# A change to a kernel

A Trainium2 kernel in raw Bass. Each change is traced through the code before it is run; then its result is given, and at the end why.

## The inputs

From the reference program:

~~~python
kernel_name = 'mk_gps_d2_gnn_r8_4cd7da'
~~~

The reference program's inputs, by name, type and shape:

~~~text
x: float32 [1024, 512]
src: int32 [33792]
dst: int32 [33792]
edge_attr_64: float32 [33792, 64]
L0_gnn_Wq: float32 [512, 512]
L0_gnn_bq: float32 [512]
L0_gnn_Wk: float32 [512, 512]
L0_gnn_bk: float32 [512]
L0_gnn_Wv: float32 [512, 512]
L0_gnn_bv: float32 [512]
L0_mix_w_qkv: float32 [512, 1536]
L0_mix_w_out: float32 [512, 512]
L0_mix_b_out: float32 [512]
L0_ffn_switch_w: float32 [16, 512]
L0_ffn_switch_b: float32 [16]
L0_ffn_expert_w: float32 [16, 512, 512]
L0_ffn_expert_b: float32 [16, 512]
L1_gnn_u: float32 [1, 16]
L1_gnn_W1: float32 [576, 1024]
L1_gnn_b1: float32 [1024]
L1_gnn_W2: float32 [1024, 512]
L1_gnn_b2: float32 [512]
L1_mix_base_centers: float32 [8, 16, 64]
L1_mix_center_deltas: float32 [8, 16, 64]
L1_mix_log_scales: float32 [8, 16]
L1_mix_log_amps: float32 [8, 16]
L1_mix_movement_scale_param: float32 [1]
L1_mix_temperature: float32 [1]
L1_mix_qkv_w: float32 [1536, 512]
L1_mix_out_w: float32 [512, 512]
L1_ffn_router_w: float32 [64, 512]
L1_ffn_w1: float32 [256, 512]
L1_ffn_b1: float32 [256]
L1_ffn_w2: float32 [512, 256]
L1_ffn_b2: float32 [512]
~~~

## The kernel

This version passes the check below. Parts that the changes do not touch are left out, as marked.

~~~python
from contextlib import ExitStack
import numpy as np
import concourse.bass as bass
from concourse import mybir
F32 = mybir.dt.float32
F32R = mybir.dt.float32r
I32 = mybir.dt.int32
BF16 = mybir.dt.bfloat16
U32 = mybir.dt.uint32
U16 = mybir.dt.uint16
ALU = mybir.AluOpType
ACT = mybir.ActivationFunctionType
AX = mybir.AxisListType.X
P = 128
N = 1024
D = 512
T = N // P
C = D // P
HALF = N // 2
TH = T // 2
EDGES = 33792
EK = 8
CHUNK = P * EK
NCH = EDGES // CHUNK
EA = 64
SCATTERS = EDGES // P
BATCH = 12
EXPERTS = 16
CAP = int(1.2 * N / EXPERTS)
SLOTS = EXPERTS * CAP
WRING = 6
E2 = 64
CAP2 = 512
HID = 1024
FFN = 256
HEADS = 8
PAIRS = HEADS // 2
HD = D // HEADS
SPLATS = 16
KROWS = 3 * SPLATS
MROWS = KROWS + 2
EPS = 1e-5
NEG = -1000000.0
BIG = 3.0e38
ATT_SCALE = float(1.0 / np.sqrt(np.float32(D)))
MIX_SCALE = 1.0 / float(np.sqrt(HD)) / N
K_ID, K_TRI, K_IOTA, K_ONE = 0, 128, 256, 384
K_TOK, K_REV16, K_REV64, K_LOQ, K_LOK, K_LO8, K_CUP, K_CDN, K_NHI = 512, 520, 536, 600, 601, 602, 610, 643, 676
K_COLS = 684
# ... lines 50 to 65 left out
    return t
def plan_jobs():
    jobs = []
    turn = [0]
    def add(*name, bank=None):
        if bank is None:
            bank = turn[0] % 8
            turn[0] += 1
        jobs.append((name, bank))
    add("span", bank=7)
    add("spanT", bank=7)
    for t in range(T):
        add("xT", 0, t, bank=t % 4)
    for m in range(C):
        add("G", m, bank=4 + m)
    for m in range(C):
        add("GK", m)
    add("VK")
    for m in range(C):
        add("M", m)
    for m in range(C):
        add("B", m)
    add("U")
    add("R")
    for m in range(C):
# ... lines 91 to 99 left out
    for it in range(T):
# ... lines 101 to 191 left out
WEIGHTS = [("mWk", 1, None), ("mWv", 3, None), ("mWo", 1, ("GK", 3)), ("mWqT", 3, ("VK",)),
# ... lines 193 to 196 left out
ROW_LOADS = [(0, 2), (2, 8), (8, 16)]
GROUPS = [((0, 2), (2, 4), (4, 6), (6, 8)), ((0, 4), (4, 7), (7, 8)), ((0, 4), (4, 8)), ((0, 4), (4, 7), (7, 8))]
def build(nc, a):
# ... lines 200 to 209 left out
    for name, _, _ in WEIGHTS:
        stage_of[name] = {"W1a": 2, "W2a": 3}.get(name, (loads[0] + loads[1]) % 2)
        place_of[name] = loads[stage_of[name]]
        loads[stage_of[name]] += 1
    last_staged = {name: max([i for i, (o, _, _) in enumerate(WEIGHTS[:windex[name]]) if stage_of[o] == stage_of[name]],
                             default=None) for name in windex}
    with ExitStack() as ctx:
        def sb(name, shape, dt=F32):
            return ctx.enter_context(nc.sbuf_tensor(name, shape, dt))
        def f32(ap):
            return ap[:].bitcast(F32)
        def sem(name):
            return ctx.enter_context(nc.semaphore(name))
        xn = sb("xn", [P, T, D])
        arena = sb("arena", [P, NCH * EK * (EA + 1)])
        wraw = sb("wraw", [P, 2, C * D])
        slot = [sb(f"slot{i}", [P, 2, C, D], F32R) for i in range(4)]
        xT = [sb(f"xT{i}", [P, 2, C, HALF], F32R) for i in range(2)]
        kst = sb("kst", [P, K_COLS])
        dstf = sb("dstf", [P, NCH, EK])
        key = sb("key", [P, SCATTERS], U32)
        rowa = sb("rowa", [P, D])
        rowb = sb("rowb", [P, D])
        agg = sb("agg", [P, T, EA])
        cols = sb("cols", [P, 176])
        keyring = sb("keyring", [P, 2, BATCH], U32)
        zero16 = sb("zero16", [P, 1], U16)
        spans = sb("spans", [P, 2, NCH])
        plan = sb("plan", [1, 2, T], I32)
        idx = sb("idx", [P, 2, T], U32)
        bank = ctx.enter_context(nc.psum_tensor("bank", [P, 8, 512], F32))
        iota = kst[:, K_IOTA:K_IOTA + P]
        ident = kst[:, K_ID:K_ID + P]
        tri = kst[:, K_TRI:K_TRI + P]
        ones = kst[:, K_ONE:K_ONE + P]
        zero_row = kst[0:1, K_TRI:K_TRI + 1].bitcast(BF16)[:, 0:1].to_broadcast([1, P])
        one_row = kst[0:1, K_ONE:K_ONE + 2 * P].bitcast(BF16)
        edges = arena[:, :].rearrange("p (c k d) -> p c k d", k=EK, d=EA + 1)
        AW = T * D
        xres = arena[:, 0:AW].rearrange("p (t d) -> p t d", t=T)
        scores = arena[:, AW:3 * AW].rearrange("p (t j) -> p t j", t=T)
        nadj = arena[:, 3 * AW:4 * AW].bitcast(U16).rearrange("p (t j) -> p t j", t=T)
        ering = arena[:, AW:AW + WRING * C * D].rearrange("p (w c d) -> p w c d", w=WRING, c=C)
        gath = arena[:, AW:2 * AW].rearrange("p (t d) -> p t d", t=T)
        aggT = arena[0:EA + 1, 2 * AW:2 * AW + N]
        w1e = arena[0:EA + 1, 2 * AW + N:2 * AW + 2 * N]
        vone = arena[:, AW:AW + T * HEADS * (HD + 1)].rearrange("p (t h m) -> p t h m", t=T, h=HEADS)
        otmp = arena[0:HD + 1, 3 * AW - 2 * N:3 * AW].rearrange("p (r i) -> p r i", r=2)
        pring = arena[:, 3 * AW:4 * AW].rearrange("p (r i) -> p r i", r=4)
        tail = arena[:, 4 * AW:4 * AW + 6 * P].rearrange("p (r t e) -> p r t e", r=6, t=T)
        big6 = arena[:, AW:AW + 8 * D].rearrange("p (r t e) -> p r t e", r=8, t=T)
        onehot = xn[:, 0:2, :].rearrange("p k (t n) -> p k t n", n=P)
        ecopy = xn[:, 2:4, :][:, :, 0:4 * (EA + 1)].rearrange("p k (t d) -> p k t d", t=4)
# ... lines 263 to 296 left out
        def dram(name, shape, dt=F32):
            return nc.dram_tensor(name, shape, dt, kind="Internal").ap()
        adjd = dram("not_adjacent", (N * N, 1), U16)
        xbuf = dram("expert_rows", (SLOTS + N, D))
# ... lines 301 to 305 left out
        w_in = [sem(f"w_in{i}") for i in range(4)]
        w_hi = sem("w_hi")
        w_split = sem("w_split")
        x_in = [sem(f"x_in{i}") for i in range(4)]
        const_in = sem("const_in")
        ids_in = sem("ids_in")
        rows_in = sem("rows_in")
        small_in = sem("small_in")
        edges_in = [sem(f"edges_in{i}") for i in range(3)]
        fills = sem("fills")
        adj_cleared = sem("adj_cleared")
        buf_cleared = sem("buf_cleared")
        keys_ready = sem("keys_ready")
        dst_ready = sem("dst_ready")
        key_copied = sem("key_copied")
        batch_ready = sem("batch_ready")
        scattered = [sem(f"scattered{i}") for i in range(2)]
        adj_in = sem("adj_in")
        xres_in = sem("xres_in")
        span_done = sem("span_done")
        plan_ready = sem("plan_ready")
        onehots = sem("onehots")
        edges_copied = sem("edges_copied")
# ... lines 329 to 368 left out
        def finished(eng, *name):
            eng.wait_ge(mm_done, index[name] + 1)
        def emptied(eng, *name):
            eng.wait_ge(evicted[bank_of[name]], turn_of[name] + 1)
        def group_number(layer, g):
            return sum(len(x) for x in GROUPS[:layer]) + g
        def at(*name):
            return bank[:, bank_of[name], :]
        def hl(buf, *where):
            return (buf[(slice(None), 0, *where)], buf[(slice(None), 1, *where)])
        hi_order = {}
        def hi_number(name):
            return hi_order[name]
# ... lines 382 to 391 left out
        def turned(t):
            return hl(xT[t // TH], slice(None), slice(t % TH * P, t % TH * P + P))
        def bankcols(name, t=None):
            return at(*name).rearrange("p (c s) -> p c s", c=C)
# ... lines 396 to 421 left out
        def _(sp):
# ... lines 423 to 444 left out
            }
            def load_weight(name):
                raw, arrived = staging[stage_of[name]], w_in[stage_of[name]]
                dst = raw.rearrange("p (c n) -> p c n", c=C)
                if last_staged[name] is not None:
                    sp.wait_ge(w_split, last_staged[name] + 1)
                if name == "F":
                    sp.dma_start(raw[:, 0:C * FFN].rearrange("p (c n) -> p c n", c=C),
                                 a["w1T"].rearrange("(c p) n -> p c n", p=P)).then_inc(arrived, 16)
                    sp.dma_start(raw[:, C * FFN:2 * C * FFN].rearrange("p (c n) -> p c n", c=2),
                                 a["w2T"].rearrange("(c p) n -> p c n", p=P)).then_inc(arrived, 16)
                else:
                    sp.dma_start(dst, wsrc[name]).then_inc(arrived, 16)
            load_weight("mWk")
            sp.wait_ge(dst_ready, 1)
            sp.wait_ge(keys_ready, 1)
            load_weight("mWv")
            sp.wait_ge(fills, 2)
            sp.dma_start(adjd.rearrange("(p a j) b -> p a (j b)", p=P, a=T),
                         agg[:, :, :].rearrange("p t e -> p (t e)").bitcast(U16).unsqueeze(1)
                         .to_broadcast([P, T, N])).then_inc(adj_cleared, 16)
            sp.dma_start(xbuf[0:SLOTS].rearrange("(p e) d -> p e d", p=CAP),
                         rowb[0:CAP, :].unsqueeze(1).to_broadcast([CAP, EXPERTS, D])).then_inc(buf_cleared, 16)
            for name, dst in (("bq_col", bqc), ("bk_col", bkc)):
                sp.dma_start(dst, a[name]).then_inc(small_in, 16)
            sp.dma_start(swT[:, :, :], a["swT"].rearrange("(c p) e -> p c e", p=P)).then_inc(small_in, 16)
            sp.dma_start(sbrow[:, :], a["L0_ffn_switch_b"].rearrange("(a e) -> a e", a=1)
                         .to_broadcast([P, EXPERTS])).then_inc(small_in, 16)
            sp.dma_start(f1c, a["ffn_b1_col"]).then_inc(small_in, 16)
            sp.dma_start(rowa[:, :], a["L0_gnn_bv"].rearrange("(a d) -> a d", a=1).to_broadcast([P, D])).then_inc(rows_in, 16)
            sp.wait_ge(buf_cleared, 16)
            sp.dma_start(rowb[:, :], a["L0_mix_b_out"].rearrange("(a d) -> a d", a=1).to_broadcast([P, D])).then_inc(rows_in, 16)
            ev = a["edge_attr_64"].rearrange("(c p k) d -> p c k d", p=P, k=EK)
            third = NCH // 3
            for i in range(3):
                for c in range(i * third, (i + 1) * third):
                    sp.dma_start(edges[:, c, :, 0:EA], ev[:, c]).then_inc(edges_in[i], 16)
            for name in ("mWo", "mWqT", "WqT", "WkT", "Wv"):
                load_weight(name)
            for n in range(T):
                emptied(sp, "seg", n)
            sp.dma_start(xres, a["x"].rearrange("(t p) d -> p t d", p=P)).then_inc(xres_in, 16)
            for i in range(2):
                sp.wait_ge(scattered[i], 16 * SCATTERS // 2)
            sp.dma_start(nadj, adjd.rearrange("(t p j) b -> p t (j b)", p=P, t=T)).then_inc(adj_in, 16)
            def load_expert(e):
                if e >= WRING:
                    finished(sp, "eY", e - WRING)
                sp.dma_start(ering[:, e % WRING], a["ewT"][e].rearrange("(c p) f -> p c f", p=P)).then_inc(ew_in[e % WRING], 16)
            def load_rows(group):
                lo, hi = ROW_LOADS[group]
                rows = f32(slot[2 + lo // 8])[0:CAP, :, :, :].rearrange("p v c d -> p (v c) d")[:, lo % 8:lo % 8 + hi - lo, :]
                sp.dma_start(rows, xbuf[lo * CAP:hi * CAP].rearrange("(e p) d -> p e d", p=CAP)).then_inc(xb_in[group], 16)
            def load_bias(e):
                if e >= 4:
                    emptied(sp, "eY", e - 4)
                sp.dma_start(eb[e % 4], a["L0_ffn_expert_b"][e:e + 1].to_broadcast([CAP, D])).then_inc(eb_in[e % 4], 16)
            sp.wait_ge(p_ready, T)
            for t in range(T):
# ... lines 504 to 526 left out
            sp.dma_start(ctr[:, 0:2, :, :], a["splat_ctr"]).then_inc(par_in, 16)
            sp.dma_start(par[:, 8, 0:1], a["L1_mix_movement_scale_param"].rearrange("(a b) -> a b", a=1).to_broadcast([P, 1])).then_inc(par_in, 16)
            sp.dma_start(par[:, 8, 1:2], a["L1_mix_temperature"].rearrange("(a b) -> a b", a=1).to_broadcast([P, 1])).then_inc(par_in, 16)
            sp.wait_ge(bias_added, 1)
            sp.dma_start(rowa[:, :], a["L1_gnn_b2"].rearrange("(a d) -> a d", a=1).to_broadcast([P, D])).then_inc(rowa_in, 16)
            sp.dma_start(rowb[:, :], a["L1_ffn_b2"].rearrange("(a d) -> a d", a=1).to_broadcast([P, D])).then_inc(rowb_in, 16)
            sp.wait_ge(res_ready, 2 * T)
            sp.dma_start(w1e[0:EA], a["L1_gnn_W1"][D:D + EA]).then_inc(w1e_in, 16)
            sp.dma_start(w1e[EA:EA + 1], a["L1_gnn_b1"].rearrange("(a n) -> a n", a=1)).then_inc(w1e_in, 16)
            for name in ("W1b", "W2b", "Lq", "Lk", "Lv", "Lo"):
                load_weight(name)
            for c in range(PAIRS):
# ... lines 539 to 549 left out
                if c == 0:
                    load_weight("F")
            sp.wait_ge(w_split, len(WEIGHTS))
            sp.dma_start(rwT, a["rwT"].rearrange("(c p) e -> p c e", p=P)).then_inc(rw_in, 16)
            ov = a["out"].rearrange("(t p) d -> t p d", p=P)
            for t in range(T):
                sp.wait_ge(y_ready, t + 1)
                sp.dma_start(ov[t], xres[:, t, :]).then_inc(out_sent, 16)
            sp.wait_ge(out_sent, 16 * T)
        @blk.gpsimd
        def _(pool):
            pool.memset(zero16[:, :], 0).then_inc(fills, 1)
            pool.wait_ge(fills, 3)
            pool.wait_ge(adj_cleared, 16)
            pool.wait_ge(keys_ready, 1)
            def scatter_half(i, h):
                pool.tensor_copy(keyring[:, h, :], key[:, bass.ds(i * (2 * BATCH) + h * BATCH, BATCH)]).then_inc(key_copied, 1)
                pool.wait_ge(key_copied, i * 2 + (h + 1))
                pool.sem_inc(batch_ready, 1)
                for b in range(BATCH):
                    pool.indirect_dma_start(adjd, bass.IndirectOffsetOnAxis(ap=keyring[:, h, b:b + 1], axis=0),
                                            zero16[:, :], None).then_inc(scattered[h], 16)
            for h in range(2):
                scatter_half(0, h)
            with pool.Fori(1, SCATTERS // (2 * BATCH)) as i:
                for h in range(2):
                    pool.wait_ge(scattered[h], i * (16 * BATCH))
                    scatter_half(i, h)
            pool.wait_ge(buf_cleared, 16)
            pool.wait_ge(route_ready, 1)
            for t in range(T):
                pool.wait_ge(xn_ready, T + t + 1)
                pool.indirect_dma_start(xbuf, bass.IndirectOffsetOnAxis(ap=idx[:, 0, t:t + 1], axis=0),
                                        xn[:, t, :], None).then_inc(rows_sent, 16)
            pool.wait_ge(route_ready, 2)
            pool.wait_ge(y_out[0], 16 * EXPERTS // 2)
            pool.wait_ge(y_out[1], 16 * EXPERTS // 2)
            finished(pool, "eY", EXPERTS - 1)
            for t in range(T):
                pool.indirect_dma_start(gath[:, t, :], None, ybuf,
                                        bass.IndirectOffsetOnAxis(ap=idx[:, 1, t:t + 1], axis=0)).then_inc(gathered[t], 16)
            pool.wait_ge(rowa_in, 16)
            for t in range(T):
                pool.wait_ge(xn_ready, 2 * T + t + 1)
                pool.tensor_tensor(xres[:, t, :], xres[:, t, :], xn[:, t, :], ALU.add).then_inc(rows_added, 1)
            for t in range(T):
                pool.wait_ge(rows_added, t + 1)
                pool.tensor_tensor(xres[:, t, :], xres[:, t, :], rowa[:, :], ALU.add).then_inc(rows_added, 1)
        @blk.tensor
        def _(pe):
            def open_bank(*name):
                if turn_of[name]:
                    pe.wait_ge(evicted[bank_of[name]], turn_of[name])
                return at(*name)
            def close(ins):
                ins.then_inc(mm_done, 1)
            def mm3(out, L, R, start, stop, **kw):
                pe.matmul(out, L[1], R[0], start=start, stop=False, **kw)
                pe.matmul(out, L[0], R[0], start=False, stop=False, **kw)
                return pe.matmul(out, L[0], R[1], start=False, stop=stop, **kw)
            def turn_rows(layer, t):
                pe.wait_ge(xn_ready, layer * T + t + 1)
                o = open_bank("xT", layer, t)
                for c in range(C):
                    ins = pe.transpose(o[:, c * P:(c + 1) * P], xn[:, t, c * P:(c + 1) * P], ident)
                close(ins)
            def xt(t, c):
                return hl(xT[t // TH], c, slice(t % TH * P, t % TH * P + P))
            def sl(s, c, lo=0, hi=D):
                return hl(slot[s], c, slice(lo, hi))
            def product(name, L, R, ks=C, waits=None):
                o = open_bank(*name)
                for k in range(ks):
                    if waits:
                        waits(k)
                    ins = mm3(o, L(k), R(k), k == 0, k == ks - 1)
                close(ins)
            def chunk(c):
                return slice(c * P, (c + 1) * P)
            def router_logits(n, w):
                e = (EXPERTS, E2)[n]
                pe.wait_ge(router_split, n + 1)
                for th in range(2):
                    for t in range(th * TH, (th + 1) * TH):
                        emptied(pe, "xT", 2 * n + 1, t)
                    o = open_bank("lT", n, th)
                    for k in range(C):
                        ins = mm3(o[0:e, :], hl(w, k), hl(xT[th], k), k == 0, k == C - 1)
                    close(ins)
                name = "rt%d" % n
                o = open_bank(name)
                for t in range(T):
                    if t % TH == 0:
                        emptied(pe, "lT", n, t // TH)
                    ins = pe.transpose(o[:, t * e:(t + 1) * e], lT[n][:, chunk(t)], ident[0:e, 0:e])
                close(ins)
            pe.wait_ge(const_in, 16)
            pe.wait_ge(span_done, 1)
            o = open_bank("span")
            close(pe.transpose(o[0:2 * NCH, 0:P], spans[:, :, :].rearrange("p a c -> p (a c)"), ident))
            emptied(pe, "span")
            o = open_bank("spanT")
            close(pe.transpose(o[0:1, 0:2 * NCH], cols[0:2 * NCH, 172:173], ident[0:2 * NCH, 0:2 * NCH]))
            for t in range(T):
                turn_rows(0, t)
                for m in range(C):
                    if t == 0:
                        open_bank("G", m)
                    ins = pe.matmul(at("G", m), xn[:, t, chunk(m)], xn[:, t, :], start=t == 0, stop=t == T - 1)
                    if t == T - 1:
                        close(ins)
            for m in range(C):
                if m == 0:
                    pe.wait_ge(w_split, windex["mWk"] + 1)
                    for k in range(C):
                        emptied(pe, "G", k)
                product(("GK", m), lambda k: sl(0, k, m * P, m * P + P), lambda k: sl(1, k))
            pe.wait_ge(w_split, windex["mWv"] + 1)
            o = open_bank("VK")
            for p in range(C):
                for k in range(C):
# ... lines 671 to 673 left out
            close(ins)
            pe.wait_ge(w_split, windex["mWo"] + 1)
            emptied(pe, "VK")
            for p in range(C):
                product(("M", p), lambda k: sl(0, 0, p * P, p * P + P), lambda k: sl(1, p), ks=1)
            pe.wait_ge(w_split, windex["mWqT"] + 1)
            for p in range(C):
                emptied(pe, "M", p)
            for m in range(C):
                product(("B", m), lambda k: sl(3, k, m * P, m * P + P), lambda k: sl(2, k))
            pe.wait_ge(w_split, windex["WkT"] + 1)
            pe.wait_ge(small_in, 80)
            o = open_bank("U")
# ... lines 687 to 702 left out
                product(("A", m), lambda k: sl(0, k, m * P, m * P + P), lambda k: sl(2, k))
            for m in range(C):
                emptied(pe, "A", m)
            for t in range(T):
                emptied(pe, "xT", 0, t)
            for th in range(2):
                for c in range(C):
                    product(("Q", c, th), lambda k: sl(3, k, c * P, c * P + P), lambda k: hl(xT[th], k))
            for i in range(3):
                pe.wait_ge(edges_in[i], 16 * (NCH // 3))
            pe.wait_ge(plan_ready, 1)
            for k in range(2):
                pe.nop().then_inc(halves, 1)
            count = pe.alloc_register("pe_half_chunks")
            pe.reg_mov(count, 0)
            for n in range(T + 1):
                if n < T:
                    o = open_bank("seg", n)[0:EA + 1, 0:P]
                    pe.matmul(o, zero_row[:, 0:EA + 1], one_row[:, 0:P], start=True, stop=False)
                    first = pe.value_load(plan[0:1, 0, n:n + 1], min_val=0, max_val=NCH - 1)
                    end = pe.value_load(plan[0:1, 1, n:n + 1], min_val=1, max_val=NCH)
                    with pe.Fori(first, end) as c:
                        done = pe.snap(count, min_val=0, max_val=2 * T * NCH)
                        for k in range(2):
                            pe.wait_ge(onehots, done + (k + 1))
                            pe.wait_ge(edges_copied, done + (k + 1))
                            for j in range(4):
                                ins = pe.matmul(o, ecopy[:, k, j, :], onehot[:, k, j, :], start=False, stop=False)
# ... lines 731 to 740 left out
            for it in range(T):
                for jh in range(2):
                    product(("S", it, jh), lambda k: hl(slot[2 * (it // TH)], k, slice(it % TH * P, it % TH * P + P)),
                            lambda k: hl(xT[jh], k))
            pe.wait_ge(w_split, windex["Wv"] + 1)
            for t in range(T):
                product(("V", t), lambda k: xt(t, k), lambda k: sl(3, k))
# ... lines 748 to 829 left out
            for n, side in enumerate("qk"):
                pe.wait_ge(w_split, windex[("Lq", "Lk")[n]] + 1)
                for c in range(PAIRS + 1):
# ... lines 833 to 835 left out
                    if c > 0:
# ... lines 837 to 839 left out
                        for th in range(2):
# ... lines 841 to 843 left out
                            close(pe.matmul(o, cblk[:, c - 1, :], qsq[:, g % 2, 0, w], start=False, stop=True))
            def stack(s, c, rows, lo, hi):
                v = slot[s][:, :, :, :].rearrange("p a (b x) d -> p (a b) (x d)", x=2)
                return v[rows, c, lo:hi]
            def krows(h, n):
                return slice(64 * (h % 2), 64 * (h % 2) + n)
            def two(o, lhsT, s, c, rows):
                for jh in range(2):
                    ins = pe.matmul(bank[:, o + jh, :], lhsT, stack(s, c, rows, jh * HALF, (jh + 1) * HALF), start=True, stop=True)
                return ins
# ... lines 854 to 927 left out
        def send_y(act, e):
            emptied(act, "eY", e)
            act.dma_start(ybuf[e * CAP:(e + 1) * CAP], ey[e % 2]).then_inc(y_out[e % 2], 16)
        def vk_at(s, v, rows, cs):
            return s[rows, v, 0, :].rearrange("p (c e) -> p c e", c=C)[:, :, cs]
        @blk.scalar
        def _(act):
            steps = [0]
            def link(ins):
                steps[0] += 1
                ins.then_inc(achain, 1)
                act.wait_ge(achain, steps[0])
            def split_weight(name):
                i = windex[name]
                _, s, after = WEIGHTS[i]
                act.wait_ge(w_in[stage_of[name]], 16 * (place_of[name] + (2 if name == "F" else 1)))
                if after:
                    finished(act, *after)
                act.activation(slot[s][:, 0, :, :].rearrange("p c d -> p (c d)"), staging[stage_of[name]], ACT.Copy).then_inc(w_hi, 1)
            def hi(name, **kw):
                (h, _), src = target(name)
                finished(act, *name)
                act.activation(h, src, kw.pop("func", ACT.Copy), **kw).then_inc(hi_done, 1)
            def deviation(layer, g):
                w = slice(*GROUPS[layer][g])
                act.wait_ge(var_ready, group_number(layer, g) + 1)
                act.activation(rstd[:, w], rstd[:, w], ACT.Sqrt).then_inc(std_ready, 1)
# ... lines 955 to 980 left out
            emptied(act, "U")
            for th in range(2):
                for c in range(C):
                    hi(("Q", c, th), func=ACT.Identity, bias=ucol[:, c:c + 1])
            split_weight("Wv")
            act.wait_ge(small_in, 80)
            act.activation(swP[:, 0], swT[:, :, :], ACT.Copy).then_inc(router_hi, 1)
            emptied(act, "R")
            for i in range(3):
                act.wait_ge(edges_in[i], 16 * (NCH // 3))
            act.wait_ge(plan_ready, 1)
            count = act.alloc_register("act_half_chunks")
            act.reg_mov(count, 0)
            for n in range(T):
                first = act.value_load(plan[0:1, 0, n:n + 1], min_val=0, max_val=NCH - 1)
                end = act.value_load(plan[0:1, 1, n:n + 1], min_val=1, max_val=NCH)
                with act.Fori(first, end) as c:
                    done = act.snap(count, min_val=0, max_val=2 * T * NCH)
                    for k in range(2):
                        act.wait_ge(halves, done + (k + 1))
                        part = edges[:, bass.ds(c, 1), 4 * k:4 * k + 4, :].rearrange("p c k d -> p (c k) d")
                        act.activation(ecopy[:, k, :, :], part, ACT.Copy).then_inc(edges_copied, 1)
                    act.reg_add(count, count, 2)
            for n in range(T):
                emptied(act, "seg", n)
            for it in range(T):
                for jh in range(2):
                    finished(act, "S", it, jh)
                    act.activation(scores[:, it, jh * HALF:(jh + 1) * HALF], at("S", it, jh), ACT.Identity,
                                   bias=rcol[:, it:it + 1], scale=ATT_SCALE).then_inc(evicted[bank_of[("S", it, jh)]], 1)
            for t in range(T):
# ... lines 1012 to 1029 left out
            for th in range(2):
                finished(act, "lT", 0, th)
                act.activation(lT[0][:, th * HALF:(th + 1) * HALF], at("lT", 0, th)[0:EXPERTS, :], ACT.Copy).then_inc(evicted[bank_of[("lT", 0, th)]], 1)
            act.wait_ge(logit_ready, 1)
            act.activation(tail[:, 1], tail[:, 1], ACT.Exp).then_inc(lexp_done, 1)
            for e in range(EXPERTS):
                finished(act, "eT", e)
                if e >= 2:
                    finished(act, "eY", e - 2)
                act.activation(xbT[e % 2], at("eT", e)[:, 0:C * CAP].rearrange("p (c s) -> p c s", c=C), ACT.Copy).then_inc(evicted[bank_of[("eT", e)]], 1)
                if e >= 1:
                    send_y(act, e - 1)
# ... lines 1042 to 1092 left out
            for step in attention_steps():
# ... lines 1094 to 1105 left out
                if step[0] == "O" and step[2] == T - 1:
                    h = step[1]
                    finished(act, "O", h)
                    if h >= 2:
                        finished(act, "oU", h - 2)
                    act.activation(otmp[:, h % 2, :], bank[0:HD + 1, 6:8, :].rearrange("p a i -> p (a i)"), ACT.Copy).then_inc(evicted[6], 1)
                if step[0] == "oT":
                    finished(act, *step)
# ... lines 1114 to 1120 left out
            act.wait_ge(rw_in, 16)
            act.activation(rwP[:, 0], rwT, ACT.Copy).then_inc(router_hi, 1)
            for t in range(T):
                hi(("xT", 3, t))
            for th in range(2):
                finished(act, "lT", 1, th)
                act.activation(lT[1][:, th * HALF:(th + 1) * HALF], at("lT", 1, th)[0:E2, :], ACT.Copy).then_inc(evicted[bank_of[("lT", 1, th)]], 1)
            act.wait_ge(logit_ready, 2)
            act.activation(big6[:, 1], big6[:, 1], ACT.Exp).then_inc(lexp_done, 1)
# ... lines 1130 to 1135 left out
        def _(dve):
            steps = [0]
            def link(ins):
                steps[0] += 1
                ins.then_inc(chain, 1)
                dve.wait_ge(chain, steps[0])
            def split_weight(name):
                i = windex[name]
                s = WEIGHTS[i][1]
                dve.wait_ge(w_hi, i + 1)
                flat = slot[s][:, :, :, :].rearrange("p v c d -> p v (c d)")
                dve.tensor_tensor(flat[:, 1], staging[stage_of[name]], f32(flat[:, 0]), ALU.subtract).then_inc(w_split, 1)
            def lo(name, bias=None, op=ALU.add):
                (h, l), src = target(name)
                dve.wait_ge(hi_done, hi_number(name) + 1)
                if bias is None:
                    ins = dve.tensor_tensor(l, src, f32(h), ALU.subtract)
                else:
                    ins = dve.scalar_tensor_tensor(l, src, bias, f32(h), op, ALU.subtract)
                ins.then_inc(evicted[bank_of[name]], 1)
            def moments(t, src):
                link(dve.bn_stats(stat[:, t, :], src))
                return dve.bn_aggr(mv[:, t, :], stat[:, t, :])
            def variance(layer, g):
                w = slice(*GROUPS[layer][g])
                dve.tensor_scalar(rstd[:, w], mv[:, w, 1], EPS, None, ALU.add).then_inc(var_ready, 1)
            def normalise(layer, g, src):
                w = slice(*GROUPS[layer][g])
                dve.wait_ge(std_ready, group_number(layer, g) + 1)
                link(dve.reciprocal(rstd[:, w], rstd[:, w]))
                for t in range(*GROUPS[layer][g]):
                    dve.tensor_scalar(xn[:, t, :], src(t), mv[:, t, 0:1], rstd[:, t:t + 1], ALU.subtract, ALU.mult).then_inc(xn_ready, 1)
            dve.memset(agg[:, :, :].rearrange("p t e -> p (t e)").bitcast(U16), 1).then_inc(fills, 1)
            dve.memset(rowb[:, :], 0.0).then_inc(fills, 1)
            link(dve.memset(edges[:, :, :, EA:EA + 1], 1.0))
            dve.wait_ge(ids_in, 48)
            dve.scalar_tensor_tensor(key[:, :], srci, float(N), dsti, ALU.mult, ALU.add).then_inc(keys_ready, 1)
            dve.tensor_copy(dstf[:, :, :].rearrange("p c k -> p (c k)"), dstc).then_inc(dst_ready, 1)
            dve.wait_ge(dst_ready, 1)
            link(dve.tensor_reduce(spans[:, 0, :], dstf[:, :, :], AX, ALU.min))
            link(dve.tensor_reduce(spans[:, 1, :], dstf[:, :, :], AX, ALU.max))
            dve.tensor_scalar(spans[:, 0, :], spans[:, 0, :], -1.0, None, ALU.mult).then_inc(span_done, 1)
            for t in range(T):
                dve.wait_ge(x_in[t // 2], 16)
                link(moments(t, xn[:, t, :]))
                if t % 2:
                    variance(0, t // 2)
                    if t > 2:
                        normalise(0, t // 2 - 1, lambda t: xn[:, t, :])
            normalise(0, 3, lambda t: xn[:, t, :])
            finished(dve, "span")
            dve.tensor_reduce(cols[0:2 * NCH, 172:173], at("span")[0:2 * NCH, 0:P], AX, ALU.max).then_inc(evicted[bank_of[("span",)]], 1)
            finished(dve, "spanT")
            scratch = slot[2][0:1, :, :, :].rearrange("p v c d -> p (v c d)")
            span = scratch[:, 0:2 * NCH]
            dve.tensor_copy(span, at("spanT")[0:1, 0:2 * NCH]).then_inc(evicted[bank_of[("spanT",)]], 1)
            for t in range(T):
                lo(("xT", 0, t))
            emptied(dve, "spanT")
            near = [scratch[:, 128 + 512 * i:128 + 512 * i + T * NCH].rearrange("p (n c) -> p n c", c=NCH) for i in range(3)]
            got = [scratch[:, 2048 + 32 * i:2048 + 32 * i + T] for i in range(4)]
            def over_n(ap):
                return ap.unsqueeze(1).to_broadcast([1, T, NCH])
            def over_c(col):
                return kst[0:1, col:col + T].unsqueeze(2).to_broadcast([1, T, NCH])
            link(dve.tensor_tensor(near[0], over_n(f32(span[:, NCH:2 * NCH])), over_c(K_LO8), ALU.is_ge))
            link(dve.tensor_tensor(near[1], over_n(f32(span[:, 0:NCH])), over_c(K_NHI), ALU.is_ge))
            link(dve.tensor_tensor(near[2], f32(near[0]), f32(near[1]), ALU.mult))
            link(dve.tensor_tensor(near[0], f32(near[2]), over_n(kst[0:1, K_CUP:K_CUP + NCH]), ALU.mult))
# ... lines 1205 to 1236 left out
            finished(dve, "U")
            dve.tensor_copy(cols[:, 136:141], at("U")[:, 0:C + 1]).then_inc(evicted[bank_of[("U",)]], 1)
            emptied(dve, "U")
            finished(dve, "R")
            dve.wait_ge(adj_cleared, 16)
            for t in range(T):
                ins = dve.tensor_tensor_reduce(wdump, xn[:, t, :], at("R"), 1.0, 0.0, ALU.mult, ALU.add, rcol[:, t:t + 1])
# ... lines 1244 to 1247 left out
            for th in range(2):
                for c in range(C):
                    lo(("Q", c, th), bias=ucol[:, c:c + 1])
            split_weight("Wv")
            dve.wait_ge(router_hi, 1)
            dve.tensor_tensor(swP[:, 1], swT[:, :, :], f32(swP[:, 0]), ALU.subtract).then_inc(router_split, 1)
            def mean_features(n):
                finished(dve, "segT", n)
                o, c = at("segT", n), tmpc[:, n % 2:n % 2 + 1]
                link(dve.tensor_scalar(c, o[:, EA:EA + 1], 1.0, None, ALU.max))
                link(dve.reciprocal(c, c))
                dve.tensor_scalar(agg[:, n, :], o[:, 0:EA], c, None, ALU.mult).then_inc(evicted[bank_of[("segT", n)]], 1)
            count = dve.alloc_register("dve_half_chunks")
            dve.reg_mov(count, 0)
            dve.wait_ge(plan_ready, 1)
            for n in range(T):
                if n:
                    link(dve.tensor_scalar(dstf[:, :, :], dstf[:, :, :], float(-P), None, ALU.add))
                first = dve.value_load(plan[0:1, 0, n:n + 1], min_val=0, max_val=NCH - 1)
                end = dve.value_load(plan[0:1, 1, n:n + 1], min_val=1, max_val=NCH)
                with dve.Fori(first, end) as c:
                    done = dve.snap(count, min_val=0, max_val=2 * T * NCH)
                    for k in range(2):
                        dve.wait_ge(halves, done + (k + 1))
                        ids = dstf[:, bass.ds(c, 1), 4 * k:4 * k + 4].rearrange("p c k -> p (c k)")
                        dve.tensor_tensor(onehot[:, k, :, :], ids.unsqueeze(2).to_broadcast([P, 4, P]),
                                          iota.unsqueeze(1).to_broadcast([P, 4, P]), ALU.is_equal).then_inc(onehots, 1)
                    dve.reg_add(count, count, 2)
                finished(dve, "seg", n)
                if n >= 2:
                    finished(dve, "segT", n - 2)
                dve.tensor_copy(seg[:, n % 2, :], at("seg", n)[0:EA + 1, 0:P]).then_inc(evicted[bank_of[("seg", n)]], 1)
                if n > 0:
                    mean_features(n - 1)
# ... lines 1282 to 1293 left out
            def mask(t):
                for jh in range(2):
                    emptied(dve, "S", t, jh)
                link(dve.copy_predicated(scores[:, t, :], nadj[:, t, :], tmpc[:, 0:1].to_broadcast([P, N])))
                link(dve.tensor_reduce(c_c[:, t:t + 1], scores[:, t, :], AX, ALU.max))
                dve.tensor_scalar(c_a[:, t:t + 1], c_c[:, t:t + 1], -1.0, None, ALU.mult).then_inc(masked, 1)
# ... lines 1300 to 1324 left out
            def before(Z, tot, cum, n):
                for t in range(1, T):
                    ins = dve.tensor_tensor(Z[:, t, :], tot[:, t - 1, :], Z[:, t - 1, :], ALU.add)
                    if t < T - 1:
                        link(ins)
                ins.then_inc(evicted[bank_of[("tot" + n,)]], 1)
                emptied(dve, "tot" + n)
                dve.tensor_tensor(Z, cum, Z, ALU.add).then_inc(evicted[bank_of[("cum" + n,)]], 1)
                emptied(dve, "cum" + n)
            L, X, OH, Y = tail[:, 0], tail[:, 1], tail[:, 2], tail[:, 3]
            def over_e(ap, e):
                return ap.unsqueeze(2).to_broadcast([P, T, e])
            def over_t(lo_, e):
                return kst[:, lo_:lo_ + e].unsqueeze(1).to_broadcast([P, T, e])
            dve.tensor_tensor(L, at("rt0")[:, 0:P].rearrange("p (t e) -> p t e", t=T),
                              sbrow[:, :].unsqueeze(1).to_broadcast([P, T, EXPERTS]), ALU.add).then_inc(evicted[bank_of[("rt0",)]], 1)
            emptied(dve, "rt0")
            link(dve.tensor_reduce(c_a, L, AX, ALU.max))
# ... lines 1343 to 1354 left out
            Z = tail[:, 4]
# ... lines 1356 to 1374 left out
            for e in range(EXPERTS):
                finished(dve, "eY", e)
                dve.wait_ge(eb_in[e % 4], 16 * (e // 4 + 1))
                if e >= 2:
                    dve.wait_ge(y_out[e % 2], 16 * (e // 2))
                dve.tensor_tensor(ey[e % 2], at("eY", e)[0:CAP, :], eb[e % 4], ALU.add).then_inc(evicted[bank_of[("eY", e)]], 1)
                if e in (6, 8):
                    split_weight("W1a" if e == 6 else "W2a")
            for g in range(2):
                finished(dve, "aggT", g)
                dve.tensor_copy(aggT[0:EA, g * HALF:(g + 1) * HALF], at("aggT", g)[0:EA, :]).then_inc(evicted[bank_of[("aggT", g)]], 1)
            dve.memset(aggT[EA:EA + 1, :], 1.0).then_inc(blk_ready, 1)
            dve.wait_ge(res_ready, T)
            dve.wait_ge(rows_sent, 16 * T)
# ... lines 1389 to 1478 left out
            for step in attention_steps():
                if step[0] == "L":
# ... lines 1481 to 1485 left out
                    dve.tensor_reduce(mx[:, h // 2 % 2, h % 2, it:it + 1], bank[:, b:b + 2, :].rearrange("p a i -> p (a i)"),
                                      AX, ALU.max).then_inc(evicted[b], 1)
                elif step[0] == "V1":
                    t = step[1]
# ... lines 1490 to 1528 left out
            def first_of(oh, logits, greatest):
                link(dve.tensor_tensor(oh, logits, over_e(greatest, E2), ALU.is_equal))
                link(dve.tensor_tensor(Y, oh, over_t(K_REV64, E2), ALU.mult))
                link(dve.tensor_reduce(c_b, Y, AX, ALU.max))
                link(dve.tensor_tensor(oh, Y, over_e(c_b, E2), ALU.is_equal))
# ... lines 1534 to 1567 left out
SHAPES = [("x", (N, D), F32), ("src_scatter", (P, SCATTERS), I32), ("dst_scatter", (P, SCATTERS), I32),
# ... lines 1569 to 1579 left out
def kernel(**inputs):
# ... lines 1581 to 1583 left out
    def turn(name):
        return np.swapaxes(given[name], -1, -2)
# ... lines 1586 to 1614 left out
    for name, shape, dt in SHAPES:
        arrays["in_" + name] = np.ascontiguousarray(laid[name])
        aps[name] = nc.dram_tensor("in_" + name, shape, dt, kind="ExternalInput").ap()
    aps["out"] = nc.dram_tensor("out_x", (N, D), F32, kind="ExternalOutput").ap()
# ... lines 1619 to 1622 left out
~~~

## The check

Each version is built for the chip and then run in the instruction-level simulator with its race detector on. The run must end, and the outputs must be finite and agree with the reference within bounds. A version can fail by a data race, a semaphore race, a deadlock, NaN or inf, wrong values, a read of memory that it has not written, or a refusal by the build. The simulator fills memory that was never written with NaN and refuses most reads of bytes that still belong to an earlier tile.

## Change 1, to the kernel above

~~~diff
--- before.py
+++ after.py
@@ -72,12 +72,12 @@
             bank = turn[0] % 8
             turn[0] += 1
         jobs.append((name, bank))
-    add("span", bank=7)
-    add("spanT", bank=7)
     for t in range(T):
         add("xT", 0, t, bank=t % 4)
     for m in range(C):
         add("G", m, bank=4 + m)
+    add("span", bank=0)
+    add("spanT", bank=1)
     for m in range(C):
         add("GK", m)
     add("VK")
@@ -221,7 +221,7 @@
         def sem(name):
             return ctx.enter_context(nc.semaphore(name))
         xn = sb("xn", [P, T, D])
-        arena = sb("arena", [P, NCH * EK * (EA + 1)])
+        arena = sb("arena", [P, max(NCH * EK * EA, 4 * T * D + 6 * P)])
         wraw = sb("wraw", [P, 2, C * D])
         slot = [sb(f"slot{i}", [P, 2, C, D], F32R) for i in range(4)]
         xT = [sb(f"xT{i}", [P, 2, C, HALF], F32R) for i in range(2)]
@@ -244,7 +244,7 @@
         ones = kst[:, K_ONE:K_ONE + P]
         zero_row = kst[0:1, K_TRI:K_TRI + 1].bitcast(BF16)[:, 0:1].to_broadcast([1, P])
         one_row = kst[0:1, K_ONE:K_ONE + 2 * P].bitcast(BF16)
-        edges = arena[:, :].rearrange("p (c k d) -> p c k d", k=EK, d=EA + 1)
+        edges = arena[:, 0:NCH * EK * EA].rearrange("p (c k d) -> p c k d", k=EK, d=EA)
         AW = T * D
         xres = arena[:, 0:AW].rearrange("p (t d) -> p t d", t=T)
         scores = arena[:, AW:3 * AW].rearrange("p (t j) -> p t j", t=T)
@@ -456,31 +456,37 @@
                 else:
                     sp.dma_start(dst, wsrc[name]).then_inc(arrived, 16)
             load_weight("mWk")
-            sp.wait_ge(dst_ready, 1)
-            sp.wait_ge(keys_ready, 1)
-            load_weight("mWv")
             sp.wait_ge(fills, 2)
             sp.dma_start(adjd.rearrange("(p a j) b -> p a (j b)", p=P, a=T),
                          agg[:, :, :].rearrange("p t e -> p (t e)").bitcast(U16).unsqueeze(1)
                          .to_broadcast([P, T, N])).then_inc(adj_cleared, 16)
-            sp.dma_start(xbuf[0:SLOTS].rearrange("(p e) d -> p e d", p=CAP),
-                         rowb[0:CAP, :].unsqueeze(1).to_broadcast([CAP, EXPERTS, D])).then_inc(buf_cleared, 16)
+            sp.wait_ge(dst_ready, 1)
+            sp.wait_ge(keys_ready, 1)
+            load_weight("mWv")
+            ev = a["edge_attr_64"].rearrange("(c p k) d -> p c (k d)", p=P, k=EK)
+            third = NCH // 3
+            def load_edges(i):
+                w = slice(i * third, (i + 1) * third)
+                sp.dma_start(edges[:, w].rearrange("p c k d -> p c (k d)"), ev[:, w]).then_inc(edges_in[i], 16)
+            load_edges(0)
+            load_weight("mWo")
             for name, dst in (("bq_col", bqc), ("bk_col", bkc)):
                 sp.dma_start(dst, a[name]).then_inc(small_in, 16)
             sp.dma_start(swT[:, :, :], a["swT"].rearrange("(c p) e -> p c e", p=P)).then_inc(small_in, 16)
             sp.dma_start(sbrow[:, :], a["L0_ffn_switch_b"].rearrange("(a e) -> a e", a=1)
                          .to_broadcast([P, EXPERTS])).then_inc(small_in, 16)
             sp.dma_start(f1c, a["ffn_b1_col"]).then_inc(small_in, 16)
+            load_weight("mWqT")
+            load_weight("WqT")
+            load_weight("WkT")
+            load_edges(1)
+            load_edges(2)
             sp.dma_start(rowa[:, :], a["L0_gnn_bv"].rearrange("(a d) -> a d", a=1).to_broadcast([P, D])).then_inc(rows_in, 16)
+            sp.dma_start(xbuf[0:SLOTS].rearrange("(p e) d -> p e d", p=CAP),
+                         rowb[0:CAP, :].unsqueeze(1).to_broadcast([CAP, EXPERTS, D])).then_inc(buf_cleared, 16)
             sp.wait_ge(buf_cleared, 16)
             sp.dma_start(rowb[:, :], a["L0_mix_b_out"].rearrange("(a d) -> a d", a=1).to_broadcast([P, D])).then_inc(rows_in, 16)
-            ev = a["edge_attr_64"].rearrange("(c p k) d -> p c k d", p=P, k=EK)
-            third = NCH // 3
-            for i in range(3):
-                for c in range(i * third, (i + 1) * third):
-                    sp.dma_start(edges[:, c, :, 0:EA], ev[:, c]).then_inc(edges_in[i], 16)
-            for name in ("mWo", "mWqT", "WqT", "WkT", "Wv"):
-                load_weight(name)
+            load_weight("Wv")
             for n in range(T):
                 emptied(sp, "seg", n)
             sp.dma_start(xres, a["x"].rearrange("(t p) d -> p t d", p=P)).then_inc(xres_in, 16)
@@ -644,12 +650,6 @@
                     ins = pe.transpose(o[:, t * e:(t + 1) * e], lT[n][:, chunk(t)], ident[0:e, 0:e])
                 close(ins)
             pe.wait_ge(const_in, 16)
-            pe.wait_ge(span_done, 1)
-            o = open_bank("span")
-            close(pe.transpose(o[0:2 * NCH, 0:P], spans[:, :, :].rearrange("p a c -> p (a c)"), ident))
-            emptied(pe, "span")
-            o = open_bank("spanT")
-            close(pe.transpose(o[0:1, 0:2 * NCH], cols[0:2 * NCH, 172:173], ident[0:2 * NCH, 0:2 * NCH]))
             for t in range(T):
                 turn_rows(0, t)
                 for m in range(C):
@@ -658,6 +658,12 @@
                     ins = pe.matmul(at("G", m), xn[:, t, chunk(m)], xn[:, t, :], start=t == 0, stop=t == T - 1)
                     if t == T - 1:
                         close(ins)
+            pe.wait_ge(span_done, 1)
+            o = open_bank("span")
+            close(pe.transpose(o[0:2 * NCH, 0:P], spans[:, :, :].rearrange("p a c -> p (a c)"), ident))
+            emptied(pe, "span")
+            o = open_bank("spanT")
+            close(pe.transpose(o[0:1, 0:2 * NCH], cols[0:2 * NCH, 172:173], ident[0:2 * NCH, 0:2 * NCH]))
             for m in range(C):
                 if m == 0:
                     pe.wait_ge(w_split, windex["mWk"] + 1)
@@ -711,6 +717,7 @@
             for i in range(3):
                 pe.wait_ge(edges_in[i], 16 * (NCH // 3))
             pe.wait_ge(plan_ready, 1)
+            pe.wait_ge(fills, 4)
             for k in range(2):
                 pe.nop().then_inc(halves, 1)
             count = pe.alloc_register("pe_half_chunks")
@@ -999,7 +1006,7 @@
                     for k in range(2):
                         act.wait_ge(halves, done + (k + 1))
                         part = edges[:, bass.ds(c, 1), 4 * k:4 * k + 4, :].rearrange("p c k d -> p (c k) d")
-                        act.activation(ecopy[:, k, :, :], part, ACT.Copy).then_inc(edges_copied, 1)
+                        act.activation(ecopy[:, k, :, 0:EA], part, ACT.Copy).then_inc(edges_copied, 1)
                     act.reg_add(count, count, 2)
             for n in range(T):
                 emptied(act, "seg", n)
@@ -1167,7 +1174,6 @@
                     dve.tensor_scalar(xn[:, t, :], src(t), mv[:, t, 0:1], rstd[:, t:t + 1], ALU.subtract, ALU.mult).then_inc(xn_ready, 1)
             dve.memset(agg[:, :, :].rearrange("p t e -> p (t e)").bitcast(U16), 1).then_inc(fills, 1)
             dve.memset(rowb[:, :], 0.0).then_inc(fills, 1)
-            link(dve.memset(edges[:, :, :, EA:EA + 1], 1.0))
             dve.wait_ge(ids_in, 48)
             dve.scalar_tensor_tensor(key[:, :], srci, float(N), dsti, ALU.mult, ALU.add).then_inc(keys_ready, 1)
             dve.tensor_copy(dstf[:, :, :].rearrange("p c k -> p (c k)"), dstc).then_inc(dst_ready, 1)
@@ -1183,14 +1189,14 @@
                     if t > 2:
                         normalise(0, t // 2 - 1, lambda t: xn[:, t, :])
             normalise(0, 3, lambda t: xn[:, t, :])
+            for t in range(T):
+                lo(("xT", 0, t))
             finished(dve, "span")
             dve.tensor_reduce(cols[0:2 * NCH, 172:173], at("span")[0:2 * NCH, 0:P], AX, ALU.max).then_inc(evicted[bank_of[("span",)]], 1)
             finished(dve, "spanT")
             scratch = slot[2][0:1, :, :, :].rearrange("p v c d -> p (v c d)")
             span = scratch[:, 0:2 * NCH]
             dve.tensor_copy(span, at("spanT")[0:1, 0:2 * NCH]).then_inc(evicted[bank_of[("spanT",)]], 1)
-            for t in range(T):
-                lo(("xT", 0, t))
             emptied(dve, "spanT")
             near = [scratch[:, 128 + 512 * i:128 + 512 * i + T * NCH].rearrange("p (n c) -> p n c", c=NCH) for i in range(3)]
             got = [scratch[:, 2048 + 32 * i:2048 + 32 * i + T] for i in range(4)]
@@ -1257,6 +1263,7 @@
                 link(dve.tensor_scalar(c, o[:, EA:EA + 1], 1.0, None, ALU.max))
                 link(dve.reciprocal(c, c))
                 dve.tensor_scalar(agg[:, n, :], o[:, 0:EA], c, None, ALU.mult).then_inc(evicted[bank_of[("segT", n)]], 1)
+            dve.memset(ecopy[:, :, :, EA:EA + 1], 1.0).then_inc(fills, 1)
             count = dve.alloc_register("dve_half_chunks")
             dve.reg_mov(count, 0)
             dve.wait_ge(plan_ready, 1)
~~~

### Trace

1. The hunks, in order.
   - Jobs: `span` moves from bank 7 to bank 0 and `spanT` from bank 7 to bank 1, both after the `xT` and `G` jobs.
   - `arena`: width becomes `max(NCH * EK * EA, 4 * T * D + 6 * P)`.
   - `edges`: last dimension 64 instead of 65, over the front of `arena`.
   - SP: the agg-to-`adjd` clear moves before the `dst_ready`/`keys_ready` waits. Edge loads become `load_edges(i)`, one DMA per third. Weight loads, `rowa` and the `xbuf` clear are reordered.
   - PE: the two span transposes move behind the `G` loop, and `pe.wait_ge(fills, 4)` is added.
   - ACT: the copy writes `ecopy[:, k, :, 0:EA]`.
   - DVE: the memset of the edges' ones column goes away, `lo(("xT", 0, t))` moves before `span`, and a memset of `ecopy[..., EA:EA+1]` increments `fills`.

2. Banks. Bank 0 now takes `xT` 0 and 4, then `span`, so `span` has turn 2 and `open_bank("span")` waits for `evicted[0]` to reach 2. Could that wait circle back? DVE supplies those evictions with `lo(("xT", 0, t))`, which now runs before `finished(dve, "span")`. PE has issued all eight `xT` transposes by then. Bank 1 behaves alike with tiles 1 and 5. Bank 7 opens with `G` 3 at turn 0. The eviction after `spanT` lets PE go on to `GK`. The rest of `plan_jobs` is partly left out, but `turn_of` is taken per bank from the order, and the printed chain has no cycle.

3. Arena size. NCH = 33792 / 1024 = 33. Then 33·8·64 = 16896, and 4·4096 + 768 = 17152, so the width is 17152 against the former 33·8·65 = 17160. `tail` ends at 4·AW + 768 = 17152, inside the tensor. The allocation does not grow.

4. Ones column. Who writes `ecopy[..., 64]` before the matmul reads it? `dve.memset(ecopy[:, :, :, EA:EA + 1], 1.0)` does, and PE waits for `fills` at 4. The four increments are `zero16`, `agg`, `rowb` and this one, so 4 requires all of them. ACT then writes only columns 0..63, so the column persists. The memory is `xn[:, 2:4]`. DVE reaches the memset after `lo(("Q", c, th))`, which is behind PE's `G` and `xT` reads of `xn` in program order; the Trainium skill states that MATMULs complete in program order. DVE's own earlier reads of `xn`, in the `tensor_tensor_reduce` loop, are followed by lines left out and by several semaphore-gated operations. Matmul operands stay inside the written 65 columns.

5. `fills` at SP. The wait `sp.wait_ge(fills, 2)` formerly stood behind `keys_ready`, which put both DVE memsets before it. Now it stands ahead. Can it pass before `agg` is written? Pool contributes one increment, DVE contributes `agg` then `rowb` on a FIFO queue. The sets that reach 2 are {zero16, agg} and {agg, rowb}, and each contains `agg`, the only buffer the `adjd` clear reads. The `xbuf` clear reads `rowb` and still follows `keys_ready`. The data is therefore safe, though two different pairs of increments can meet this wait, which a semaphore check might report on some schedules.

6. `fills` at Pool. `pool.wait_ge(fills, 3)` used to need every increment. With a fourth from DVE, could `agg`, `rowb` and the new memset meet it without `zero16`? Nothing printed orders the DVE memset after Pool's own memset. It would need Pool's first instruction to lag behind DVE's work through `Q`. This is a second ambiguity of the same kind, possible in logic and remote in time.

7. Edge loads, producer side. `ev` is `"(c p k) d -> p c (k d)"`, so `ev[:, w]` is [128, 11, 512], and `edges[:, w]` rearranged is [128, 11, 512] as well. Shapes agree and dimension 0 is the partition. Each call does
   `sp.dma_start(edges[:, w].rearrange(...), ev[:, w]).then_inc(edges_in[i], 16)`.
   With `third` = 11, `load_edges(0)` covers chunks 0..10, `load_edges(1)` 11..21 and `load_edges(2)` 22..32. Each is called once. Every `edges_in[i]` thus ends at 16. The former loop issued eleven DMAs per third, ending at 11·16 = 176.

8. Edge loads, consumer side. PE has
   `for i in range(3): pe.wait_ge(edges_in[i], 16 * (NCH // 3))`.
   That is 16·11 = 176. The hunk at that place shows the line as unchanged context above the added `fills` wait. ACT has the same wait before its `plan_ready` wait, and no hunk alters it. Does another increment fill the gap? The three semaphores are incremented in the printed code only by `load_edges`; the Trainium skill's DMA page has the completion increment count up to the stated 16 once all data has landed, so one DMA adds 16 and no more. 16 never reaches 176.

9. Following the stop. PE finishes `Q` and blocks at `edges_in[0] >= 176`. It never issues the `nop` instructions that raise `halves`. ACT blocks at its own copy of the wait. DVE gets through its memset and, once `plan_ready` is raised, waits at `halves >= 1` inside its first `Fori`. SP issues `load_weight("Wv")` at the latest and then sits in `emptied(sp, "seg", 0)`, which needs DVE's copy of `seg`. Pool can finish its scatters and then waits for `route_ready`. Nobody left can add to `edges_in`.

10. Remaining reorderings. The weight order mWk, mWv, mWo, mWqT, WqT, WkT, Wv is kept, so `last_staged` still counts rightly. `small_in` still receives five DMAs, 80. `load_edges(1)` and `load_edges(2)` come after WkT's load, whose `w_split` waits depend only on earlier work. `rowb` is reloaded only after `buf_cleared` reaches 16. None of these blocks before the stop above.

11. Weighing. The `edges_in` shortfall holds on every schedule: 176 is awaited, 16 is delivered. The `fills` ambiguities in steps 5 and 6 leave the `agg` bytes safe, and the Pool one needs an unlikely lag; whether a check reports them earlier depends on the schedule. The hang ranks first. The expected outcome is that the run stops with PE and ACT waiting on `edges_in[0]`.

Verdict before the run: it deadlocks (chance of passing: 3 in 100).

### Result

The version failed with a semaphore race.

~~~text
SemaphoreRace: SP (I-62) waits for semaphore $127 fills >= 2, which can be met by Pool (I-257) (incremented it to 1), DVE (I-5687) (incremented it to 2) and also by DVE (I-5687) (incremented it to 2), DVE (I-5688) (incremented it to 3): on hardware the wait may pass after either.
~~~

## Trying a fix

Step 5 found it: SP I-62 waits for fills >= 2; Pool I-257 is zero16's memset, DVE I-5687 agg's, I-5688 rowb's. Count 3 needs all three and, through adj_cleared, orders the fourth increment for step 6's Pool wait. Steps 7 and 8's edges_in shortfall is mended too.

~~~diff
--- before.py
+++ after.py
@@ -457,5 +457,5 @@
                     sp.dma_start(dst, wsrc[name]).then_inc(arrived, 16)
             load_weight("mWk")
-            sp.wait_ge(fills, 2)
+            sp.wait_ge(fills, 3)
             sp.dma_start(adjd.rearrange("(p a j) b -> p a (j b)", p=P, a=T),
                          agg[:, :, :].rearrange("p t e -> p (t e)").bitcast(U16).unsqueeze(1)
@@ -716,5 +716,5 @@
                     product(("Q", c, th), lambda k: sl(3, k, c * P, c * P + P), lambda k: hl(xT[th], k))
             for i in range(3):
-                pe.wait_ge(edges_in[i], 16 * (NCH // 3))
+                pe.wait_ge(edges_in[i], 16)
             pe.wait_ge(plan_ready, 1)
             pe.wait_ge(fills, 4)
@@ -995,5 +995,5 @@
             emptied(act, "R")
             for i in range(3):
-                act.wait_ge(edges_in[i], 16 * (NCH // 3))
+                act.wait_ge(edges_in[i], 16)
             act.wait_ge(plan_ready, 1)
             count = act.alloc_register("act_half_chunks")
~~~

SP now needs all three early increments. DVE waits for adj_cleared, whose DMA follows that wait, before it can add the fourth, so the Pool wait at 3 and PE wait at 4 are unambiguous. No cycle arises, since Pool increments before it waits. Each edges_in target now equals its single DMA's 16. The remaining risk is a hazard in left-out lines from the reordered loads or the ones memset in xn; a pass is likely. Chance of passing: 82 in 100.

The patched version passed the check.

The run confirms that the patched version has no fault which the check finds; it was not run on a chip. The patch cures the ambiguity. It orders more than the clear needs: SP's clear, which reads only `agg`, now also waits for the `rowb` and `zero16` memsets. The hunks were tested only together, so no run shows the `edges_in` stop by itself. Nothing printed needs further mending.

## Why change 1 failed

The simulator reports a wait for at least a count, where the increments already ordered ahead of it do not reach the count by themselves, when an increment outside the counted set can take the place of a counted one and is ordered neither after the wait nor after the counted increments. Here `rowb`'s increment is not ordered after the wait, nor after Pool's increment, which the wait counted. Before the change, `keys_ready`, raised behind both DVE memsets, stood ahead of this SP wait, so those two increments had already brought `fills` to at least 2 when SP came to it.

On a chip this wait alone looks harmless. Both pairs contain the `agg` memset, DVE's queue is strict FIFO in the Trainium skill's PSUM page, and the clear behind the wait reads only `agg`. The `rowb` reader follows `keys_ready`. This is reasoned, not run.

The trace in hindsight. Step 5 found the right wait and both pairs, then settled it with "a semaphore check might report on some schedules". Step 11 ranked it below the hang because the hang is certain "on every schedule". The unchecked assumption was that the report depends on the schedule: it rests on which increments are ordered, and Pool's increment is ordered against neither of the two DVE increments. The wait also comes earlier. On SP it stands right after `load_weight("mWk")`, whereas PE meets `pe.wait_ge(edges_in[i], 16 * (NCH // 3))` after `G` and `Q`.

Steps 7 to 9 hold as arithmetic: one DMA gives 16 and 176 is awaited. The failing run stopped before that hang could show. In the patched version PE and ACT wait for 16.

Step 6 is also sound in logic for the failing version, where Pool's `pool.wait_ge(fills, 3)` could be met without `zero16`. The patched version leaves that line alone: SP's wait at 3 needs `zero16`, and `dve.wait_ge(adj_cleared, 16)` holds the fourth increment behind it.

To carry over. When a wait on a semaphore shared by several engines is moved ahead of another wait, or a further increment is added to that semaphore, list every set of increments that can meet it. Where the increments already ordered ahead of the wait do not reach the count by themselves, an increment outside the counted set that can take the place of a counted one and is ordered neither after the wait nor after the counted increments is a semaphore race, even if every set contains the data needed.
